# Causal prefix sums of the values moved from fp32 matmuls to split F32R matmuls, with their tiles, set-up and semaphores

A Trainium2 kernel in raw Bass, reviewed for correctness before it was run.

## The reference

~~~python
import numpy as np
import jax
import jax.numpy as jnp
def _softmax(x, axis=-1):
    return jax.nn.softmax(x, axis=axis)
def _gelu(x):
    return jax.nn.gelu(x, approximate=True)
def _silu(x):
    return jax.nn.silu(x)
def _sigmoid(x):
    return jax.nn.sigmoid(x)
def _layernorm(x, axis=-1, eps=1e-05):
    m = jnp.mean(x, axis=axis, keepdims=True)
    v = jnp.var(x, axis=axis, keepdims=True)
    return (x - m) / jnp.sqrt(v + eps)
def _scatter_add(tgt, idx, src, axis=0):
    return tgt.at[idx].add(src)
def _segment_sum(src, seg, n):
    return jax.ops.segment_sum(src, seg, n)
kernel_name = 'mk_seq_postln_d1_jaxref_r4_65d54b'
def setup_inputs(seed: int=0):
    np.random.seed(seed)
    _w = jnp.asarray
    def _L0_attn_setup():
        import jax, jax.numpy as jnp
        import numpy as np
        D_MODEL = 256
        N_HEAD = 16
        HEAD_DIM = D_MODEL // N_HEAD
        EPS = 1e-06
        B, T = (4, 256)
        def _eml(x, agg, eps=EPS):
            return jnp.log(jnp.abs(x) + eps) - jnp.log(agg + eps)
        def _split_heads(t):
            b, s, _ = t.shape
            return t.reshape(b, s, N_HEAD, HEAD_DIM).transpose(0, 2, 1, 3)
        key = jax.random.key(seed)
        k0, k1, k2, k3 = jax.random.split(key, 4)
        x = jax.random.normal(k0, (B, T, D_MODEL), dtype=jnp.float32)
        bound = 0.1 / np.sqrt(D_MODEL)
        w_qkv = jax.random.uniform(k1, (3 * D_MODEL, D_MODEL), jnp.float32, -bound, bound)
        w_ky = jax.random.uniform(k2, (D_MODEL, D_MODEL), jnp.float32, -bound, bound)
        w_proj = jax.random.uniform(k3, (D_MODEL, D_MODEL), jnp.float32, -bound, bound)
        return {'x': x, 'w_qkv': w_qkv, 'w_ky': w_ky, 'w_proj': w_proj}
    _L0_attn_in = _L0_attn_setup()
    def _L0_ffn_setup():
        import jax, jax.numpy as jnp
        import numpy as np
        D_IN, D_HID = (256, 1024)
        def _ternary(key, shape):
            return jax.random.randint(key, shape, -1, 2).astype(jnp.float32)
        def _tlin(x, w, s):
            return jnp.einsum('bsi,oi->bso', x, w) * s
        key = jax.random.key(seed)
        ks = jax.random.split(key, 12)
        inv = lambda fan: 1.0 / np.sqrt(fan).astype(np.float32)
        return {'x': jax.random.normal(ks[0], (4, 512, D_IN), dtype=jnp.float32), 'w1_w': _ternary(ks[1], (D_HID, D_IN)), 'w1_s': jax.random.uniform(ks[2], (D_HID,), dtype=jnp.float32) * inv(D_IN), 'w2_w': _ternary(ks[3], (D_HID, D_IN)), 'w2_s': jax.random.uniform(ks[4], (D_HID,), dtype=jnp.float32) * inv(D_IN), 'h1_w': _ternary(ks[5], (D_HID, D_HID)), 'h1_s': jax.random.uniform(ks[6], (D_HID,), dtype=jnp.float32) * inv(D_HID), 'h2_w': _ternary(ks[7], (D_HID, D_HID)), 'h2_s': jax.random.uniform(ks[8], (D_HID,), dtype=jnp.float32) * inv(D_HID), 'w3_w': _ternary(ks[9], (D_IN, D_HID)), 'w3_s': jax.random.uniform(ks[10], (D_IN,), dtype=jnp.float32) * inv(D_HID)}
    _L0_ffn_in = _L0_ffn_setup()
    _d = {'L0_attn_x': _L0_attn_in['x'], 'L0_attn_w_qkv': _L0_attn_in['w_qkv'], 'L0_attn_w_ky': _L0_attn_in['w_ky'], 'L0_attn_w_proj': _L0_attn_in['w_proj'], 'L0_ffn_w1_w': _L0_ffn_in['w1_w'], 'L0_ffn_w1_s': _L0_ffn_in['w1_s'], 'L0_ffn_w2_w': _L0_ffn_in['w2_w'], 'L0_ffn_w2_s': _L0_ffn_in['w2_s'], 'L0_ffn_h1_w': _L0_ffn_in['h1_w'], 'L0_ffn_h1_s': _L0_ffn_in['h1_s'], 'L0_ffn_h2_w': _L0_ffn_in['h2_w'], 'L0_ffn_h2_s': _L0_ffn_in['h2_s'], 'L0_ffn_w3_w': _L0_ffn_in['w3_w'], 'L0_ffn_w3_s': _L0_ffn_in['w3_s']}
    _x0 = _d['L0_attn_x']
    _d['L0_attn_x'] = jax.random.normal(jax.random.fold_in(jax.random.key(seed), 1), (8, 512, 256), dtype=_x0.dtype)
    del _x0
    return _d
def reference(L0_attn_x, L0_attn_w_qkv, L0_attn_w_ky, L0_attn_w_proj, L0_ffn_w1_w, L0_ffn_w1_s, L0_ffn_w2_w, L0_ffn_w2_s, L0_ffn_h1_w, L0_ffn_h1_s, L0_ffn_h2_w, L0_ffn_h2_s, L0_ffn_w3_w, L0_ffn_w3_s):
    def _L0_attn_ref(x, w_qkv, w_ky, w_proj):
        import jax, jax.numpy as jnp
        import numpy as np
        D_MODEL = 256
        N_HEAD = 16
        HEAD_DIM = D_MODEL // N_HEAD
        EPS = 1e-06
        B, T = (4, 256)
        def _eml(x, agg, eps=EPS):
            return jnp.log(jnp.abs(x) + eps) - jnp.log(agg + eps)
        def _split_heads(t):
            b, s, _ = t.shape
            return t.reshape(b, s, N_HEAD, HEAD_DIM).transpose(0, 2, 1, 3)
        b, t, _ = x.shape
        qkv = x @ w_qkv.T
        q, k, v = jnp.split(qkv, 3, axis=-1)
        q, k, v = (_split_heads(q), _split_heads(k), _split_heads(v))
        scale = 1.0 / np.sqrt(HEAD_DIM)
        L = jnp.einsum('bhqd,bhkd->bhqk', q, k) * scale
        mask = jnp.tril(jnp.ones((t, t), dtype=L.dtype))[None, None]
        k_y = _split_heads(x @ w_ky.T)
        L_y = jnp.einsum('bhqd,bhkd->bhqk', q, k_y) * scale
        agg = jnp.sum(jnp.exp(jnp.clip(L_y, -15.0, 15.0)) * mask, axis=-1, keepdims=True) + EPS
        r = _eml(L, agg)
        w = jax.nn.softplus(r) * mask
        A = w / (jnp.sum(w, axis=-1, keepdims=True) + EPS)
        out = jnp.einsum('bhqk,bhkd->bhqd', A, v)
        out = out.transpose(0, 2, 1, 3).reshape(b, t, D_MODEL)
        return out @ w_proj.T
    def _L0_ffn_ref(x, w1_w, w1_s, w2_w, w2_s, h1_w, h1_s, h2_w, h2_s, w3_w, w3_s):
        import jax, jax.numpy as jnp
        import numpy as np
        D_IN, D_HID = (256, 1024)
        def _ternary(key, shape):
            return jax.random.randint(key, shape, -1, 2).astype(jnp.float32)
        def _tlin(x, w, s):
            return jnp.einsum('bsi,oi->bso', x, w) * s
        h = jax.nn.silu(_tlin(x, w1_w, w1_s)) * _tlin(x, w2_w, w2_s)
        h = jax.nn.gelu(_tlin(h, h1_w, h1_s), approximate=False)
        h = jax.nn.gelu(_tlin(h, h2_w, h2_s), approximate=False)
        return _tlin(h, w3_w, w3_s)
    x = L0_attn_x
    x = _layernorm(x + _L0_attn_ref(x, L0_attn_w_qkv, L0_attn_w_ky, L0_attn_w_proj), axis=-1)
    x = _layernorm(x + _L0_ffn_ref(x, L0_ffn_w1_w, L0_ffn_w1_s, L0_ffn_w2_w, L0_ffn_w2_s, L0_ffn_h1_w, L0_ffn_h1_s, L0_ffn_h2_w, L0_ffn_h2_s, L0_ffn_w3_w, L0_ffn_w3_s), axis=-1)
    return x
_drawn_inputs = setup_inputs
def setup_inputs(seed=0):
    import zlib
    import numpy as np
    out = dict(_drawn_inputs(seed))
    spreads = {}
    factors = {'L0_attn_w_qkv': 8.0,
     'L0_attn_w_ky': 8.0,
     'L0_attn_w_proj': 8.0,
     'L0_ffn_w1_w': 8.0,
     'L0_ffn_w1_s': 8.0,
     'L0_ffn_w2_w': 8.0,
     'L0_ffn_w2_s': 8.0,
     'L0_ffn_h1_w': 8.0,
     'L0_ffn_h1_s': 8.0,
     'L0_ffn_h2_w': 8.0,
     'L0_ffn_h2_s': 8.0,
     'L0_ffn_w3_w': 8.0,
     'L0_ffn_w3_s': 8.0}
    for name, (base, spread) in spreads.items():
        noise = np.random.default_rng([zlib.crc32(name.encode()), seed]).standard_normal(out[name].shape)
        drawn = base * np.exp(spread * noise) if base else spread * noise
        out[name] = jnp.asarray(drawn.astype(out[name].dtype))
    for name, factor in factors.items():
        out[name] = (out[name] * factor).astype(out[name].dtype)
    return out
~~~

## The kernel before

This version passed the check below.

Parts that the change does not touch are left out, as marked.

~~~python
import math
from contextlib import ExitStack
import numpy as np
import concourse.bass as bass
from concourse import mybir
F32 = mybir.dt.float32
F32R = mybir.dt.float32r
I32 = mybir.dt.int32
ALU = mybir.AluOpType
ACT = mybir.ActivationFunctionType
AX = mybir.AxisListType
P = 128
BATCH, T, D = 8, 512, 256
H, HD = 16, 16
F = 1024
TI = T // P
DT = D // P
FT = F // P
HU = H // 2
PAIRS = HU // 2
UNITS = 2 * BATCH
SW = 32
QUAD = P // SW
ONE, EXP = HD, HD + 1
EPS = 1e-6
LN_EPS = 1e-5
CLIP = 15.0
FF_COLS = {}
# ... lines 29 to 32 left out
FF_TOTAL = _at
PIECE = 512
PIECES = FF_TOTAL // PIECE
STEPS = 4
LN_STEPS = 3 * TI + 1
ATT_STEPS = 4
CHUNKS = 3
BEATS = 2 * CHUNKS
LAG = BEATS + CHUNKS
CHUNK_TILES = (((0, 0),), ((0, 3), (P, 1)), ((0, 2),))
CHUNK_COLS = (512, 512, 256)
DIAGONALS = (1, 2, 1)
KEEP_FROM = (P, 0, P)
RING = 3
E_RING = 2
BANK_PAIRS = 3
FIRST_CHECK = 3
CHECK_BEATS = (0, 2, 3, 4)
EARLY = (0, CHUNKS)
CLIPS = (2, 3, 4, 6, 7, 8)
W_ZONE = 70 * 1024
F_RING = 4
LAYER_TILES = 4 * FT
class Unit:
    def __init__(self, batch, half):
        self.batch, self.half = batch, half
        self.index = 2 * batch + half
    def shift(self, n):
        half = self.half + n
        return Unit(self.batch + half // 2, half % 2)
def reach(engine, sem, value):
    if isinstance(value, int) and value <= 0:
        return
    engine.wait_ge(sem, value)
def reach_alone(engine, sem, value, passed):
    reach(engine, sem, value)
    engine.sem_inc(passed, 1)
def program(nc, a, x1, wf, out):
    with ExitStack() as ctx:
        to_the_end, until_y_ends, until_w_ends, second = {}, {}, {}, {}
        at = nc.sbuf_base + -nc.sbuf_base % 32
        END_ZONE, Y_ZONE, SHARED = 23 * 1024, 80 * 1024, 185 * 1024 - 128
        def place(zone, start, size):
            zone["at"], zone["end"] = start, start + size
        place(to_the_end, at, END_ZONE)
        place(until_y_ends, at + END_ZONE, Y_ZONE)
        place(until_w_ends, at + END_ZONE + SHARED - W_ZONE, W_ZONE)
        place(second, at + END_ZONE, SHARED)
        def put(zone, name, shape, dt):
            size = 4 * math.prod(shape[1:])
            here = zone["at"]
            zone["at"] = here + size + -size % 32
            assert zone["at"] <= zone["end"], name
            return nc.alloc_sbuf_tensor_at(name, shape, dt, offset=here)
        def kept(name, shape, dt=F32):
            return put(to_the_end, name, shape, dt)
        def of_y(name, shape, dt=F32):
            return put(until_y_ends, name, shape, dt)
        def of_w(name, shape, dt=F32):
            return put(until_w_ends, name, shape, dt)
        def of_ff(name, shape, dt=F32):
            return put(second, "f_" + name, shape, dt)
        def sem(name):
            return ctx.enter_context(nc.semaphore(name))
        score = ctx.enter_context(nc.psum_tensor("score_banks", [P, 2 * BANK_PAIRS, T], F32))
        acc = ctx.enter_context(nc.psum_tensor("acc_bank", [P, T], F32))
        misc = ctx.enter_context(nc.psum_tensor("misc_bank", [P, T], F32))
        w_in = of_y("w_in", [P, DT, 4, D])
        wp = kept("wp", [P, DT, D])
        ident = kept("ident", [P, P])
        tri = of_y("tri", [P, 2, P])
        keep = of_w("keep", [P, T + P], I32)
        count = kept("count", [P, TI])
        sum_exp = of_y("sum_exp", [P, SW])
        xq, xv = of_y("xq", [P, DT, T]), of_y("xv", [P, DT, T])
        xq_hi, xq_lo = of_y("xq_hi", [P, DT, T], F32R), of_y("xq_lo", [P, DT, T], F32R)
        w_hi, w_lo = of_y("w_hi", [P, DT, 2, D], F32R), of_y("w_lo", [P, DT, 2, D], F32R)
        q_full = [of_w(f"q_full{t}", [P, T]) for t in range(2)]
        ky_full, k_full, qc_full = of_y("ky_full", [P, T]), of_w("k_full", [P, T]), of_w("qc_full", [P, T])
        q_hi, q_lo = of_y("q_hi", [P, T], F32R), of_y("q_lo", [P, T], F32R)
        ky_hi, ky_lo = of_y("ky_hi", [P, T], F32R), of_y("ky_lo", [P, T], F32R)
        k_hi, k_lo = of_w("k_hi", [P, T], F32R), of_w("k_lo", [P, T], F32R)
        qc_hi, qc_lo = of_w("qc_hi", [P, T], F32R), of_w("qc_lo", [P, T], F32R)
        q_stack = [of_y(f"q_stack{g}", [P, T], F32R) for g in range(2)]
        qc_stack = [of_w(f"qc_stack{g}", [P, T], F32R) for g in range(2)]
        ky_stack = [of_y(f"ky_stack{g}", [P, 2, T], F32R) for g in range(2)]
        k_stack = [of_w(f"k_stack{g}", [P, 2, T], F32R) for g in range(2)]
        v_before = of_y("v_before", [P, TI - 1, HU, HD])
        v_aug = [of_w(f"v_aug{t}", [P, TI, HU, SW]) for t in range(2)]
        e_ring = of_y("e_ring", [P, E_RING, QUAD, T])
        w_ring = of_w("w_ring", [P, RING, QUAD, T])
        w_raw = e_ring[:].rearrange("p r h c -> p (r h c)")[:, 0:DT * 4 * D].rearrange("p (k n c) -> p k n c", k=DT, n=4)
        acc_copy = kept("acc_copy", [P, T])
        agg_eps = of_w("agg_eps", [P, TI, 2 * HU])
        c_cols = of_w("c_cols", [P, TI, 2 * HU])
        c_spread = of_w("c_spread", [P, TI, HU, HD])
        att_raw = kept("att_raw", [P, TI, H, HD + 1])
        base = kept("base", [P, TI, H])
        v_sum = of_w("v_sum", [P, TI, H, HD])
        base_v = kept("base_v", [P, TI, H, HD])
# ... lines 133 to 169 left out
        q_stacked = [sem(f"q_stacked{g}") for g in range(2)]
        ky_stacked = [sem(f"ky_stacked{g}") for g in range(2)]
        k_stacked = [sem(f"k_stacked{g}") for g in range(2)]
        qc_stacked = [sem(f"qc_stacked{g}") for g in range(2)]
        y_scores, w_scores = sem("y_scores"), sem("w_scores")
        exp_done, e_clipped, e_masked, e_summed = sem("exp_done"), sem("e_clipped"), sem("e_masked"), sem("e_summed")
        abs_done, ln_done, w_summed = sem("abs_done"), sem("ln_done"), sem("w_summed")
        acc_copied, acc_flipped = sem("acc_copied"), sem("acc_flipped")
        agg_kept, att_kept = sem("agg_kept"), sem("att_kept")
        cols_step = sem("cols_step")
        spread_ready, qc_made, qc_hi_made = sem("spread_ready"), sem("qc_made"), sem("qc_hi_made")
        base_made = sem("base_made")
        v_added = sem("v_added")
        v_sum_ready, v_sum_copied = sem("v_sum_ready"), sem("v_sum_copied")
        base_step, att_step = sem("base_step"), sem("att_step")
        turned, turned_kept = sem("turned"), sem("turned_kept")
        proj_ready, res_made = sem("proj_ready"), sem("res_made")
        ln_step, root_made = sem("ln_step"), sem("root_made")
        x1_stored = sem("x1_stored")
        piece_in = [sem(f"piece_in{t}") for t in range(2)]
        piece_split, piece_compared = sem("piece_split"), sem("piece_compared")
        differ_added, wf_copied = sem("differ_added"), sem("wf_copied")
        pool_passed, sp_passed, dve_passed = sem("pool_passed"), sem("sp_passed"), sem("dve_passed")
        norm_tiles = dict(passed=dve_passed, ln_step=ln_step, root_made=root_made, res=res, stats=stats, mv=mv, var_eps=var_eps,
                          minus_half=minus_half, rstd=rstd)
# ... lines 195 to 237 left out
        ALL, NONE = (0, 1, 2, 3, 4, 5), ()
# ... lines 239 to 255 left out
        def _(sp):
# ... lines 257 to 261 left out
            sp.dma_start(wp[:], a["wp"]).then_inc(consts_in, 16)
            sp.dma_start(tri[:], a["tri"]).then_inc(consts_in, 16)
            sp.dma_start(count[:], a["count"]).then_inc(consts_in, 16)
            def stack(to, place, src, g, stacked):
# ... lines 266 to 305 left out
            def load_feed_forward():
                sp.wait_ge(e_summed, BEATS * UNITS)
                sp.wait_ge(v_sum_ready, UNITS)
                sp.wait_ge(piece_compared, PIECES)
                sp.wait_ge(wf_copied, 16 * PIECES)
# ... lines 311 to 328 left out
            def store_chunk(c):
                reach_alone(sp, f_ln_step, LN_STEPS * c + LN_STEPS, sp_passed)
                sp.dma_start(out[c].rearrange("(i p) d -> p i d", p=P), f_res[:]).then_inc(stored, 16)
            def slot(k, y=True, project=True, w=ALL, next_x=None, output=None, norm=None, check=None, final=False, **_):
                if y and k.half == 0:
                    reach_alone(sp, v_ready, k.index, sp_passed)
# ... lines 335 to 380 left out
        def _(pool):
            for t in range(2):
                nc.gpsimd.memset(v_aug[t][:, :, :, HD:SW], 0.0)
            nc.gpsimd.memset(minus_half[:], -0.5)
            nc.gpsimd.memset(sum_exp[:], 0.0).then_inc(made_once, 1)
            pool.wait_ge(made_once, 1)
            for t in range(2):
                nc.gpsimd.memset(v_aug[t][:, :, :, ONE:ONE + 1], 1.0)
            nc.gpsimd.memset(sum_exp[:, EXP:EXP + 1], 1.0).then_inc(made_once, 1)
            def mask_e(k, t):
                reach_alone(pool, e_clipped, clipped(k, t), pool_passed)
                n = DIAGONALS[t % CHUNKS]
                tiles = e_ring[:, t % E_RING, :, 0:P * n].rearrange("p h (b c) -> p h b c", b=n)
                nc.gpsimd.affine_select(out=tiles, in_=tiles, compare_op=ALU.is_ge, fill=0.0, base=0,
                                        pattern=[[0, QUAD], [0, n], [1, P]], channel_multiplier=-1).then_inc(e_masked, 1)
            def ky_rest(u):
                reach_alone(pool, ky_hi_made, u.index + 1, pool_passed)
                nc.gpsimd.tensor_tensor(ky_lo[:], ky_full[:], ky_hi[:].bitcast(F32), ALU.subtract).then_inc(ky_lo_made, 1)
            def q_rest(u):
                reach_alone(pool, q_hi_made, u.index + 1, pool_passed)
                nc.gpsimd.tensor_tensor(q_lo[:], q_full[u.half][:], q_hi[:].bitcast(F32), ALU.subtract).then_inc(q_lo_made, 1)
            def k_rest(u):
                reach_alone(pool, k_hi_made, u.index + 1, pool_passed)
                nc.gpsimd.tensor_tensor(k_lo[:], k_full[:], k_hi[:].bitcast(F32), ALU.subtract).then_inc(k_lo_made, 1)
            def add_values(u):
                reach(pool, v_made, u.index + 1)
                reach_alone(pool, v_sum_ready, u.index, pool_passed)
                nc.gpsimd.tensor_copy(v_before[:, 0, :, :], v_aug[u.half][:, 0, :, 0:HD]).then_inc(v_added, 1)
                for i in range(1, TI - 1):
                    reach(pool, v_added, (TI - 1) * u.index + i)
                    nc.gpsimd.tensor_tensor(v_before[:, i, :, :], v_before[:, i - 1, :, :], v_aug[u.half][:, i, :, 0:HD],
                                            ALU.add).then_inc(v_added, 1)
            def base_times(b):
                reach(pool, v_sum_copied, 2 * (b + 1))
                reach(pool, base_made, 2 * (b + 1))
                reach(pool, turned, 2 * b)
                nc.gpsimd.tensor_tensor(base_v[:].rearrange("p i h d -> p (i h) d"), v_sum[:].rearrange("p i h d -> p (i h) d"),
                                        base[:].rearrange("p i h -> p (i h)").unsqueeze(2).to_broadcast([P, TI * H, HD]),
                                        ALU.mult).then_inc(base_step, 1)
                nc.gpsimd.tensor_tensor(base_sum[:], base[:], count[:].unsqueeze(2).to_broadcast([P, TI, H]),
                                        ALU.mult).then_inc(base_step, 1)
            def slot(k, y=True, project=True, divide=None, norm=None, final=False, **_):
                for t in range(BEATS):
                    if t == 0 and divide is not None:
                        base_times(divide)
                    if t == 4 and norm is not None and not final:
                        norm_root(nc, pool, norm, norm_tiles)
                    if y:
                        mask_e(k, t)
                    if t == 1 and project:
                        ky_rest(k.shift(1))
                    if t == 3 and project:
                        q_rest(k.shift(1))
                    if t == 4 and y:
                        k_rest(k)
                    if t == 5 and y:
                        add_values(k)
            q_rest(Unit(0, 0))
            ky_rest(Unit(0, 0))
            run(slot, pool.Fori)
            norm_root(nc, pool, BATCH - 2, norm_tiles)
            norm_root(nc, pool, BATCH - 1, norm_tiles)
            with pool.Fori(0, BATCH) as c:
                norm_root(nc, pool, c, f_norm)
        @block.scalar
        def _(act):
            nc.scalar.preload_act_table_set("natural_log_exp_and_others")
            def natural_order(n):
                act.wait_ge(kind_in[n], 16)
                for kt in range(DT):
                    for half in range(2):
                        m = slice(P * half, P * half + P)
                        nc.scalar.copy(w_in[:, kt, n, m].rearrange("p (q r d) -> p q r d", q=PAIRS, r=2),
                                       w_raw[:, kt, n, m].rearrange("p (r d q) -> p q r d", r=2, d=HD)).then_inc(kind_made, 1)
            def split_weights():
                act.wait_ge(kind_made, 3 * 2 * DT)
# ... lines 457 to 461 left out
            def q_keep(u):
                reach(act, q_ready, u.index + 1)
                reach(act, qc_made, u.index - 1)
                nc.scalar.mul(q_full[u.half][:], misc[:], HD ** -0.5).then_inc(q_made, 1)
            def q_halve(u):
                reach(act, q_made, u.index + 1)
# ... lines 468 to 470 left out
            def ky_keep(u):
                reach(act, ky_ready, u.index + 1)
                reach(act, ky_lo_made, u.index)
                nc.scalar.copy(ky_full[:], misc[:]).then_inc(ky_made, 1)
                for g in range(2):
                    reach(act, ky_stacked[g], 64 * u.index)
                reach(act, ky_made, u.index + 1)
                nc.scalar.copy(ky_hi[:], ky_full[:]).then_inc(ky_hi_made, 1)
            def k_keep(u):
                reach(act, k_ready, u.index + 1)
                reach(act, k_lo_made, u.index)
                nc.scalar.copy(k_full[:], misc[:]).then_inc(k_made, 1)
                for g in range(2):
                    reach(act, k_stacked[g], 64 * u.index)
                reach(act, k_made, u.index + 1)
                nc.scalar.copy(k_hi[:], k_full[:]).then_inc(k_hi_made, 1)
            def v_keep(u):
# ... lines 488 to 490 left out
                nc.scalar.copy(v_aug[u.half][:, :, :, 0:HD],
                               misc[:].rearrange("p (i h d) -> p i h d", i=TI, h=HU)).then_inc(v_made, 1)
            def exps(k, t):
                cols = CHUNK_COLS[t % CHUNKS]
# ... lines 495 to 510 left out
            def v_sum_keep(v):
# ... lines 512 to 514 left out
                nc.scalar.copy(v_sum[:, :, HU * v.half:HU * v.half + HU, :],
                               misc[:].rearrange("p (i h d) -> p i h d", i=TI, h=HU)).then_inc(v_sum_copied, 1)
            def turn_keep(b, ct):
                reach(act, turned, 2 * b + ct + 1)
                reach(act, proj_ready, 2 * b)
                nc.scalar.copy(att_t[:, ct, :], misc[:]).then_inc(turned_kept, 1)
            def copy_sums(k, g, sums):
                if sums[0]:
# ... lines 523 to 527 left out
            def keep_att(k, g, aggs):
# ... lines 529 to 536 left out
                heads = att_raw[:, :, HU * u.half:HU * u.half + HU, :].rearrange("p i (g r) c -> p i g r c", g=2)
                nc.scalar.copy(heads[:, :, m // CHUNKS, :, :], sums[:, :, :, 0:HD + 1]).then_inc(att_kept, 1)
            def piece_halve(k, s):
                n = STEPS * (k.index - FIRST_CHECK) + s - 1
# ... lines 541 to 554 left out
            def gelu(c, layer, m):
# ... lines 556 to 558 left out
                nc.scalar.activation(h_full[m % 2][:], f_bank[m % F_RING], ACT.Gelu,
                                     scale=scales[:, 1 + layer, m:m + 1]).then_inc(gelu_done, 1)
            def chunk(c, first):
                for m in range(FT):
                    gated(c, m)
# ... lines 564 to 566 left out
                for layer in (1, 2):
                    for m in range(FT):
# ... lines 569 to 575 left out
                        if layer == 2 and m in (3, 4):
                            f_turn_hi(c + 1, m - 3, f_turn)
            def slot(k, y=True, project=True, w=ALL, before=(True, True), next_x=None, output=None, check=None, final=False, **_):
                for t in range(BEATS):
                    sums = sums_of(t, y, w, before)
# ... lines 581 to 631 left out
        def _(dve):
            nc.vector.memset(differ_sum[:], 0.0).then_inc(differ_added, 1)
            nc.vector.memset(ones[:], 1.0).then_inc(ones_made, 1)
            def natural_order(n):
                dve.wait_ge(kind_in[n], 16)
                for kt in range(DT):
                    for half in range(2):
                        m = slice(P * half, P * half + P)
                        nc.vector.tensor_copy(w_in[:, kt, n, m].rearrange("p (q r d) -> p q r d", q=PAIRS, r=2),
                                              w_raw[:, kt, n, m].rearrange("p (r d q) -> p q r d", r=2, d=HD)).then_inc(kind_made, 1)
            def make_keep():
                dve.wait_ge(consts_in, 64)
                for at in range(0, T + P, P):
                    nc.vector.tensor_copy(keep[:, at:at + P], tri[:, min(at // (2 * P), 1), :]).then_inc(keep_made, 1)
                dve.wait_ge(keep_made, 5)
                nc.vector.tensor_scalar(keep[:], keep[:], 31, 31, ALU.logical_shift_left, ALU.arith_shift_right).then_inc(keep_made, 1)
                dve.wait_ge(keep_made, 6)
                nc.vector.tensor_scalar(keep[:], keep[:], 0x7FFFFFFF, None, ALU.bitwise_and).then_inc(keep_made, 1)
                dve.wait_ge(keep_made, 7)
            def split_weights():
                dve.wait_ge(w_hi_made, 1)
                nc.vector.tensor_tensor(w_lo[:], w_in[:, :, 0:2, :], w_hi[:].bitcast(F32), ALU.subtract).then_inc(w_lo_made, 1)
            def split_x(b):
                reach(dve, xq_hi_made, b + 1)
                nc.vector.tensor_tensor(xq_lo[:], xq[:], xq_hi[:].bitcast(F32), ALU.subtract).then_inc(xq_split, 1)
            def clip(k, t):
                cols = CHUNK_COLS[t % CHUNKS]
# ... lines 659 to 676 left out
            def keep_agg(k, g):
# ... lines 678 to 680 left out
                nc.vector.tensor_scalar(of_quad(agg_eps[:, :, HU:2 * HU], g), sums[:, :, :, EXP], EPS, EPS,
                                        ALU.add, ALU.add).then_inc(agg_kept, 1)
            def factors(v):
                start = 4 * v.index
                reach(dve, agg_kept, 2 * (v.index + 1))
                reach(dve, spread_ready, v.index)
                nc.vector.tensor_scalar(agg_eps[:, :, 0:HU], agg_eps[:, :, HU:2 * HU], EPS, None, ALU.add).then_inc(cols_step, 1)
                reach(dve, cols_step, start + 1)
                nc.vector.reciprocal(c_cols[:], agg_eps[:]).then_inc(cols_step, 1)
                reach(dve, cols_step, start + 2)
                nc.vector.tensor_copy(c_spread[:], c_cols[:, :, 0:HU].unsqueeze(3).to_broadcast([P, TI, HU, HD])).then_inc(cols_step, 2)
            def qc_make(v):
                reach(dve, spread_ready, v.index + 1)
                reach(dve, q_lo_made, v.index + 1)
                reach(dve, qc_lo_made, v.index)
                nc.vector.tensor_tensor(qc_full[:], misc[:], q_full[v.half][:], ALU.mult).then_inc(qc_made, 1)
                for g in range(2):
                    reach(dve, qc_stacked[g], 32 * v.index)
                reach(dve, qc_made, v.index + 1)
                nc.vector.tensor_copy(qc_hi[:], qc_full[:]).then_inc(qc_hi_made, 1)
                reach(dve, qc_hi_made, v.index + 1)
                nc.vector.tensor_tensor(qc_lo[:], qc_full[:], qc_hi[:].bitcast(F32), ALU.subtract).then_inc(qc_lo_made, 1)
            def normalise(b):
                add_base(b)
                divide_sums(b)
            def add_base(b):
# ... lines 707 to 712 left out
                nc.vector.scalar_tensor_tensor(out=att_den[:], in0=raw[:, :, ONE], scalar=EPS,
                                               in1=base_sum[:].rearrange("p i h -> p (i h)"),
                                               op0=ALU.add, op1=ALU.add).then_inc(att_step, 1)
                nc.vector.tensor_tensor(sums, sums, raw[:, :, 0:HD], ALU.add).then_inc(att_step, 1)
                reach(dve, att_step, start + 2)
                nc.vector.reciprocal(att_inv[:], att_den[:]).then_inc(att_step, 1)
            def divide_sums(b):
                sums = base_v[:].rearrange("p i h d -> p (i h) d")
                reach(dve, att_step, ATT_STEPS * b + 3)
                nc.vector.tensor_tensor(sums, sums,
                                        att_inv[:].unsqueeze(2).to_broadcast([P, TI * H, HD]), ALU.mult).then_inc(att_step, 1)
            def residual(b, half):
                reach(dve, xn_in, 16 * (b + 1))
                reach(dve, proj_ready, 2 * b + half + 1)
                two = slice(2 * half, 2 * half + 2)
                nc.vector.tensor_tensor(res[:, two, :], misc[:].rearrange("p (i d) -> p i d", i=2), res[:, two, :],
                                        ALU.add).then_inc(res_made, 1)
            def compare_piece(k, s):
                f, of = (k.index - FIRST_CHECK, s - 1) if s else (k.index - FIRST_CHECK - 1, STEPS - 1)
# ... lines 732 to 736 left out
                if of == STEPS - 1:
                    reach(dve, piece_compared, STEPS * (f + 1))
                    nc.vector.tensor_tensor(differ_sum[:], differ_sum[:], differ[:], ALU.add).then_inc(differ_added, 1)
            def sum_differences():
                dve.wait_ge(differ_summed, 1)
                nc.vector.tensor_reduce(ones[0:1, 0:1], misc[0:1, 0:STEPS], AX.X, ALU.add).then_inc(total_made, 1)
                dve.wait_ge(total_made, 1)
                nc.vector.tensor_copy(inexact[0:1, 0:1], ones[0:1, 0:1]).then_inc(inexact_made, 1)
            def f_turn_lo(c, ct, banks):
                dve.wait_ge(f_turned_hi, 2 * c + ct + 1)
                nc.vector.tensor_tensor(xt_lo[:, ct, :], banks[ct], xt_hi[:, ct, :].bitcast(F32),
                                        ALU.subtract).then_inc(f_turned_lo, 1)
            def lo(c, n, hi_buf, lo_buf):
                m = n % FT
# ... lines 751 to 875 left out
        def _(pe):
# ... lines 877 to 881 left out
            def project_t(u, kind, x, done):
                m = slice(P * u.half, P * u.half + P)
                for kt in range(DT):
                    mm = nc.tensor.matmul(misc[:], w_in[:, kt, kind, m], x[:, kt, :], start=kt == 0, stop=kt == DT - 1)
                mm.then_inc(done, 1)
            def project_split(u, kind, done, kts=range(DT)):
                m = slice(P * u.half, P * u.half + P)
# ... lines 889 to 893 left out
                if DT - 1 in kts:
                    mm.then_inc(done, 1)
            def q_proj(u, kts=range(DT)):
                if 0 in kts:
# ... lines 898 to 908 left out
            def v_proj(u):
# ... lines 910 to 912 left out
                for i in range(TI):
                    tok = slice(P * i, P * i + P)
                    for kt in range(DT):
                        mm = nc.tensor.matmul(misc[:, tok], xv[:, kt, tok], w_in[:, kt, 3, m], start=kt == 0, stop=kt == DT - 1)
                mm.then_inc(v_ready, 1)
            def scores(t, pair, left, right):
                for at, j in CHUNK_TILES[t % CHUNKS]:
# ... lines 920 to 933 left out
            def scores_w(k, t, y):
# ... lines 935 to 941 left out
                scores(t, w_pair, k_stack[g], qc_stack[g]).then_inc(w_scores, 1)
            def sum_keys(t, at_ring, ring, stationary, first, last):
                for at, j in CHUNK_TILES[t % CHUNKS]:
                    for r in range(QUAD):
# ... lines 946 to 948 left out
            def sum_exps(k, t, alone):
                reach(pe, e_masked, y_beat(k, t) + 1)
                if t % CHUNKS == 0:
                    reach(pe, acc_copied, 2 * k.index + t // CHUNKS)
                sum_keys(t, t % E_RING, e_ring, lambda j, r: sum_exp[:], True, alone).then_inc(e_summed, 1)
            def sum_weights(k, t, alone):
                u, m = weights_of(k, t)
                reach(pe, ln_done, 2 * w_beat(k, t) + 2)
                reach(pe, v_made, u.index + 1)
                if alone and t % CHUNKS == 0:
                    reach(pe, acc_copied, 2 * k.index + t // CHUNKS)
                sum_keys(t, t % RING, w_ring, lambda j, r: v_aug[u.half][:, j, QUAD * (m // CHUNKS) + r, :], alone, True).then_inc(w_summed, 1)
            def flip_sums(k, g, sums):
                n = 2 * k.index + g
# ... lines 963 to 967 left out
                take_misc(*readers)
                reach(pe, acc_copied, n + 1)
                for i in range(TI):
                    mm = nc.tensor.transpose(misc[:, P * i:P * i + P], acc_copy[:, P * i:P * i + P], ident[:])
                mm.then_inc(acc_flipped, 1)
            def spread_c(v):
                take_misc((qc_made, v.index + 1))
                reach(pe, cols_step, 4 * (v.index + 1))
                for i in range(TI):
                    mm = nc.tensor.transpose(misc[:, P * i:P * i + P],
                                             c_spread[:, i, :, :].rearrange("p h d -> p (h d)"), ident[:])
                mm.then_inc(spread_ready, 1)
            def sum_values(v):
                take_misc((v_sum_copied, v.index + 1))
                reach(pe, v_made, v.index + 1)
                values = v_aug[v.half][:, :, :, 0:HD]
                nc.tensor.matmul(misc[:], tri[:, 0, :], values.rearrange("p i h d -> p (i h) d"), start=True, stop=False)
            def sum_prefixes(v):
                reach(pe, v_added, (TI - 1) * (v.index + 1))
                nc.tensor.matmul(misc[:, P:T], tri[:, 1, :], v_before[:].rearrange("p i h d -> p (i h d)"), start=False,
                                 stop=True).then_inc(v_sum_ready, 1)
            def turn(b, ct):
                take_misc((turned_kept, 2 * b + ct + 1))
                reach(pe, att_step, ATT_STEPS * (b + 1))
                for i in range(TI):
                    mm = nc.tensor.transpose(misc[:, P * i:P * i + P], att[:, i, P * ct:P * ct + P], ident[:])
                mm.then_inc(turned, 1)
            def project_out(b, half):
                take_misc((res_made, 2 * b + half + 1))
                reach(pe, turned_kept, 2 * (b + 1))
                for i2 in range(2):
                    i = 2 * half + i2
                    tok = slice(P * i, P * i + P)
                    for ct in range(DT):
                        mm = nc.tensor.matmul(misc[:, D * i2:D * i2 + D], att_t[:, ct, tok], wp[:, ct, :],
                                              start=ct == 0, stop=ct == DT - 1)
                mm.then_inc(proj_ready, 1)
            def sum_differences():
                take_misc((total_made, 1))
                pe.wait_ge(ones_made, 1)
                pe.wait_ge(differ_added, PIECES // STEPS + 1)
                nc.tensor.matmul(misc[0:1, 0:STEPS], ones[:, 1:2], differ_sum[:], start=True, stop=True).then_inc(differ_summed, 1)
            def f_turn_x(c, banks):
                pe.wait_ge(f_turn_in, 16 * c + 16)
                for ct in range(DT):
                    for i in range(TI):
                        mm = nc.tensor.transpose(banks[ct][:, P * i:P * i + P], x_turn[:, i, P * ct:P * ct + P], ident[:])
                    mm.then_inc(f_turned, 1)
            def both(dt, out, weight, hi, lo, first, last, weight_left=True):
                for n, half in enumerate((hi, lo)):
                    left, right = (weight, half) if weight_left else (half, weight)
                    mm = nc.tensor.matmul(out, left.bitcast(dt), right.bitcast(dt), start=first and n == 0, stop=last and n == 1)
                return mm
            def attention_tail(layer, m):
# ... lines 1022 to 1025 left out
                if (layer, m) in ((0, 6), (0, 7)):
                    project_out(BATCH - 1, m - 6)
            def chunk(dt, c, first):
                pe.wait_ge(f_turned_lo, 2 * c + 2)
                for m in range(FT):
                    for n, name in enumerate(("w1", "w2")):
# ... lines 1032 to 1035 left out
                        for kt in range(DT):
                            mm = both(dt, f_bank[g % F_RING], f_w[name][:, kt, P * m:P * m + P],
                                      xt_hi[:, kt, :], xt_lo[:, kt, :], kt == 0, kt == DT - 1)
                        mm.then_inc(f_ready, 1)
                for layer, (name, hi, lo) in enumerate((("h1", ha_hi, ha_lo), ("h2", hb_hi, hb_lo))):
                    pe.wait_ge(f_w_in[name], 16)
                    for m in range(FT):
# ... lines 1043 to 1047 left out
                        for kt in range(FT):
                            if m == 0:
                                pe.wait_ge(h_split, 3 * FT * c + FT * layer + kt + 1)
                            mm = both(dt, f_bank[m % F_RING], f_w[name][:, kt, P * m:P * m + P],
                                      hi[:, kt, :], lo[:, kt, :], kt == 0, kt == FT - 1)
                        mm.then_inc(f_ready, 1)
                        if first:
                            attention_tail(layer, m)
# ... lines 1056 to 1063 left out
                for i in range(TI):
# ... lines 1065 to 1070 left out
                    if i % 2:
                        mm.then_inc(f_out_ready, 1)
            def feed_forward(dt, readers):
                misc_readers[:] = readers
# ... lines 1075 to 1077 left out
            def slot(k, y=True, project=True, w=ALL, before=(True, True), output=None, norm=None, first_in_loop=False, total=False,
# ... lines 1079 to 1081 left out
                for t in range(BEATS):
# ... lines 1083 to 1091 left out
                        spread_c(k.shift(-1))
                    if t == 3 and project:
                        q_proj(k.shift(1), (0,))
                    if t == 4 and (y or 0 in w) and not final:
                        flip_sums(k, 0, (y, 0 in w))
                    if t == 5 and y:
                        v_proj(k)
                    if sums[0]:
                        sum_exps(*last, not sums[1])
                    if t in w:
                        scores_w(k, t, y)
                    if t == 0 and 3 in w:
                        sum_prefixes(k.shift(-1))
                    if t == 3 and project:
                        q_proj(k.shift(1), (1,))
                    if t == 2 and final:
                        reach(pe, abs_done, 2 * w_beat(k, 1) + 1)
                        f_turn_x(0, f_out)
                    if t == 3 and total:
                        sum_differences()
                    if t == 1 and project:
                        ky_proj(k.shift(1))
                    if t in (2, 3) and output is not None:
                        turn(output, t - 2)
                    if t == 2 and norm is not None:
                        project_out(norm, 1)
                    if t == 4 and y:
                        k_proj(k)
                    if t == 5 and output is not None:
                        project_out(output, 0)
                    if sums[1]:
                        sum_weights(*last, not sums[0])
            pe.wait_ge(kind_made, 3 * 2 * DT)
            pe.wait_ge(w_lo_made, 1)
            q_proj(Unit(0, 0))
            ky_proj(Unit(0, 0))
            pe.wait_ge(kind_in[3], 16)
            pe.wait_ge(consts_in, 64)
            pe.wait_ge(made_once, 2)
            run(slot, pe.Fori)
            readers = list(misc_readers)
            pe.wait_ge(abs_done, 2 * BEATS * UNITS)
            pe.wait_ge(inexact_made, 1)
            bits = pe.value_load(inexact[0:1, 0:1], min_val=0)
            with pe.If(bits == 0):
                feed_forward(F32R, readers)
            with pe.Else():
                feed_forward(F32, readers)
def norm_statistics(nc, dve, b, s):
    for half in range(2):
        norm_rows(nc, b, half, s)
# ... lines 1143 to 1146 left out
def norm_aggregate(nc, dve, b, s):
# ... lines 1148 to 1151 left out
    reach(dve, s["ln_step"], base + 2 * TI)
    nc.vector.tensor_scalar(s["var_eps"][:], s["mv"][:, :, 1], LN_EPS, None, ALU.add).then_inc(s["ln_step"], 1)
def norm_root(nc, pool, b, s):
    reach(pool, s["ln_step"], LN_STEPS * b + 2 * TI + 1)
    nc.gpsimd.tensor_tensor(s["rstd"][:], s["var_eps"][:], s["minus_half"][:], ALU.pow).then_inc(s["root_made"], 1)
def norm_apply(nc, dve, b, s):
    reach(dve, s["root_made"], b + 1)
    for i in range(TI):
        nc.vector.tensor_scalar(s["res"][:, i, :], s["res"][:, i, :], s["mv"][:, i, 0:1], s["rstd"][:, i:i + 1],
                                ALU.subtract, ALU.mult).then_inc(s["ln_step"], 1)
def build(nc, a, out):
    x1 = nc.dram_tensor("x1", [BATCH, P, TI, D], F32, kind="Internal").ap()
    wf = nc.dram_tensor("wf_copy", [PIECES, P, PIECE], F32, kind="Internal").ap()
    program(nc, a, x1, wf, out)
def kernel(L0_attn_x, L0_attn_w_qkv, L0_attn_w_ky, L0_attn_w_proj, L0_ffn_w1_w, L0_ffn_w1_s, L0_ffn_w2_w,
# ... lines 1167 to 1193 left out
    a = {n[3:]: nc.dram_tensor(n, v.shape, mybir.dt.from_np(v.dtype), kind="ExternalInput").ap() for n, v in arrays.items()}
    out = nc.dram_tensor("out", (BATCH, T, D), F32, kind="ExternalOutput").ap()
# ... lines 1196 to 1198 left out
~~~

## The change

The running sums of V over earlier tokens were formed by fp32 matmuls against `tri`, with GpSimd first adding up whole token blocks into `v_before`. The new version has GpSimd split each unit's values into an F32R high part and a rest. TensorE then multiplies both halves by an F32R copy of the 0/1 triangles, and a zero-stride moving operand adds each block to every later block. This removes the serial block additions on GpSimd and replaces fp32 matmuls with F32R ones at nearly fp32 accuracy. The attention zone grows by 4 KiB for the new tiles, and VectorE makes `tri_r` once during set-up.

~~~diff
--- before.py
+++ after.py
@@ -70,9 +70,9 @@
 def program(nc, a, x1, wf, out):
     with ExitStack() as ctx:
         to_the_end, until_y_ends, until_w_ends, second = {}, {}, {}, {}
         at = nc.sbuf_base + -nc.sbuf_base % 32
-        END_ZONE, Y_ZONE, SHARED = 23 * 1024, 80 * 1024, 185 * 1024 - 128
+        END_ZONE, Y_ZONE, SHARED = 23 * 1024, 84 * 1024, 185 * 1024 - 128
         def place(zone, start, size):
             zone["at"], zone["end"] = start, start + size
         place(to_the_end, at, END_ZONE)
         place(until_y_ends, at + END_ZONE, Y_ZONE)
@@ -99,9 +99,9 @@
         misc = ctx.enter_context(nc.psum_tensor("misc_bank", [P, T], F32))
         w_in = of_y("w_in", [P, DT, 4, D])
         wp = kept("wp", [P, DT, D])
         ident = kept("ident", [P, P])
-        tri = of_y("tri", [P, 2, P])
+        tri, tri_r = of_y("tri", [P, 2, P]), of_y("tri_r", [P, 2, P], F32R)
         keep = of_w("keep", [P, T + P], I32)
         count = kept("count", [P, TI])
         sum_exp = of_y("sum_exp", [P, SW])
         xq, xv = of_y("xq", [P, DT, T]), of_y("xv", [P, DT, T])
@@ -116,9 +116,9 @@
         q_stack = [of_y(f"q_stack{g}", [P, T], F32R) for g in range(2)]
         qc_stack = [of_w(f"qc_stack{g}", [P, T], F32R) for g in range(2)]
         ky_stack = [of_y(f"ky_stack{g}", [P, 2, T], F32R) for g in range(2)]
         k_stack = [of_w(f"k_stack{g}", [P, 2, T], F32R) for g in range(2)]
-        v_before = of_y("v_before", [P, TI - 1, HU, HD])
+        v_hi, v_lo = of_y("v_hi", [P, TI, HU * HD], F32R), of_y("v_lo", [P, TI, HU * HD], F32R)
         v_aug = [of_w(f"v_aug{t}", [P, TI, HU, SW]) for t in range(2)]
         e_ring = of_y("e_ring", [P, E_RING, QUAD, T])
         w_ring = of_w("w_ring", [P, RING, QUAD, T])
         w_raw = e_ring[:].rearrange("p r h c -> p (r h c)")[:, 0:DT * 4 * D].rearrange("p (k n c) -> p k n c", k=DT, n=4)
@@ -178,9 +178,9 @@
         agg_kept, att_kept = sem("agg_kept"), sem("att_kept")
         cols_step = sem("cols_step")
         spread_ready, qc_made, qc_hi_made = sem("spread_ready"), sem("qc_made"), sem("qc_hi_made")
         base_made = sem("base_made")
-        v_added = sem("v_added")
+        v_hi_made, v_lo_made = sem("v_hi_made"), sem("v_lo_made")
         v_sum_ready, v_sum_copied = sem("v_sum_ready"), sem("v_sum_copied")
         base_step, att_step = sem("base_step"), sem("att_step")
         turned, turned_kept = sem("turned"), sem("turned_kept")
         proj_ready, res_made = sem("proj_ready"), sem("res_made")
@@ -401,16 +401,16 @@
                 nc.gpsimd.tensor_tensor(q_lo[:], q_full[u.half][:], q_hi[:].bitcast(F32), ALU.subtract).then_inc(q_lo_made, 1)
             def k_rest(u):
                 reach_alone(pool, k_hi_made, u.index + 1, pool_passed)
                 nc.gpsimd.tensor_tensor(k_lo[:], k_full[:], k_hi[:].bitcast(F32), ALU.subtract).then_inc(k_lo_made, 1)
-            def add_values(u):
+            def split_values(u):
+                values = v_aug[u.half][:, :, :, 0:HD]
+                hi, lo = (half[:].rearrange("p i (h d) -> p i h d", h=HU) for half in (v_hi, v_lo))
                 reach(pool, v_made, u.index + 1)
                 reach_alone(pool, v_sum_ready, u.index, pool_passed)
-                nc.gpsimd.tensor_copy(v_before[:, 0, :, :], v_aug[u.half][:, 0, :, 0:HD]).then_inc(v_added, 1)
-                for i in range(1, TI - 1):
-                    reach(pool, v_added, (TI - 1) * u.index + i)
-                    nc.gpsimd.tensor_tensor(v_before[:, i, :, :], v_before[:, i - 1, :, :], v_aug[u.half][:, i, :, 0:HD],
-                                            ALU.add).then_inc(v_added, 1)
+                nc.gpsimd.tensor_copy(hi, values).then_inc(v_hi_made, 1)
+                reach(pool, v_hi_made, u.index + 1)
+                nc.gpsimd.tensor_tensor(lo, values, hi.bitcast(F32), ALU.subtract).then_inc(v_lo_made, 1)
             def base_times(b):
                 reach(pool, v_sum_copied, 2 * (b + 1))
                 reach(pool, base_made, 2 * (b + 1))
                 reach(pool, turned, 2 * b)
@@ -433,9 +433,9 @@
                         q_rest(k.shift(1))
                     if t == 4 and y:
                         k_rest(k)
                     if t == 5 and y:
-                        add_values(k)
+                        split_values(k)
             q_rest(Unit(0, 0))
             ky_rest(Unit(0, 0))
             run(slot, pool.Fori)
             norm_root(nc, pool, BATCH - 2, norm_tiles)
@@ -640,8 +640,9 @@
                         nc.vector.tensor_copy(w_in[:, kt, n, m].rearrange("p (q r d) -> p q r d", q=PAIRS, r=2),
                                               w_raw[:, kt, n, m].rearrange("p (r d q) -> p q r d", r=2, d=HD)).then_inc(kind_made, 1)
             def make_keep():
                 dve.wait_ge(consts_in, 64)
+                nc.vector.tensor_copy(tri_r[:], tri[:]).then_inc(made_once, 1)
                 for at in range(0, T + P, P):
                     nc.vector.tensor_copy(keep[:, at:at + P], tri[:, min(at // (2 * P), 1), :]).then_inc(keep_made, 1)
                 dve.wait_ge(keep_made, 5)
                 nc.vector.tensor_scalar(keep[:], keep[:], 31, 31, ALU.logical_shift_left, ALU.arith_shift_right).then_inc(keep_made, 1)
@@ -976,17 +977,22 @@
                 for i in range(TI):
                     mm = nc.tensor.transpose(misc[:, P * i:P * i + P],
                                              c_spread[:, i, :, :].rearrange("p h d -> p (h d)"), ident[:])
                 mm.then_inc(spread_ready, 1)
+            def sum_half(half, first, last):
+                nc.tensor.matmul(misc[:], tri_r[:, 0, :], half[:].rearrange("p i c -> p (i c)"), start=first, stop=False)
+                for i in range(TI - 1):
+                    later = misc[:, P * (i + 1):T].rearrange("p (n c) -> p n c", c=P)
+                    mm = nc.tensor.matmul(later, tri_r[:, 1, :], half[:, i:i + 1, :].to_broadcast([P, TI - 1 - i, P]),
+                                          start=False, stop=last and i == TI - 2)
+                return mm
             def sum_values(v):
                 take_misc((v_sum_copied, v.index + 1))
-                reach(pe, v_made, v.index + 1)
-                values = v_aug[v.half][:, :, :, 0:HD]
-                nc.tensor.matmul(misc[:], tri[:, 0, :], values.rearrange("p i h d -> p (i h) d"), start=True, stop=False)
-            def sum_prefixes(v):
-                reach(pe, v_added, (TI - 1) * (v.index + 1))
-                nc.tensor.matmul(misc[:, P:T], tri[:, 1, :], v_before[:].rearrange("p i h d -> p (i h d)"), start=False,
-                                 stop=True).then_inc(v_sum_ready, 1)
+                reach(pe, v_hi_made, v.index + 1)
+                sum_half(v_hi, True, False)
+            def sum_rests(v):
+                reach(pe, v_lo_made, v.index + 1)
+                sum_half(v_lo, False, True).then_inc(v_sum_ready, 1)
             def turn(b, ct):
                 take_misc((turned_kept, 2 * b + ct + 1))
                 reach(pe, att_step, ATT_STEPS * (b + 1))
                 for i in range(TI):
@@ -1100,9 +1106,9 @@
                         sum_exps(*last, not sums[1])
                     if t in w:
                         scores_w(k, t, y)
                     if t == 0 and 3 in w:
-                        sum_prefixes(k.shift(-1))
+                        sum_rests(k.shift(-1))
                     if t == 3 and project:
                         q_proj(k.shift(1), (1,))
                     if t == 2 and final:
                         reach(pe, abs_done, 2 * w_beat(k, 1) + 1)
@@ -1126,9 +1132,9 @@
             q_proj(Unit(0, 0))
             ky_proj(Unit(0, 0))
             pe.wait_ge(kind_in[3], 16)
             pe.wait_ge(consts_in, 64)
-            pe.wait_ge(made_once, 2)
+            pe.wait_ge(made_once, 3)
             run(slot, pe.Fori)
             readers = list(misc_readers)
             pe.wait_ge(abs_done, 2 * BEATS * UNITS)
             pe.wait_ge(inexact_made, 1)
~~~

## The check

The check is the build for the chip, then a run in the instruction-level simulator with its race detector on. The run must end, and the outputs must be finite and agree with the reference within bounds. The ways it can end:

A. it passes
B. a data race: two accesses to the same memory (SBUF, PSUM or DRAM) that nothing orders, a PSUM bank conflict among them
C. a semaphore race: a wait that different increments can meet, or an increment or clear that is not ordered with a wait and can change what the wait sees
D. deadlock or hang: instructions wait on each other for ever, whether the build finds the cycle, the simulator stops, or the run times out
E. NaN or inf turns up in an output or on the way
F. wrong values: finite, but they differ from the reference by more than the check allows
G. a read of memory that was never written or still holds another tile's data, or an access out of bounds
H. the build refuses the kernel: no space, an operand or instruction that the hardware rules do not allow, or a check of the builder such as low-precision accumulation
I. the chip stops the program with an error

## The review, before the run

**Least trusted: `made_once`.** Before the change only GpSimd raised it. The `sum_exp` memset gives the first increment, `pool.wait_ge(made_once, 1)` follows, and the memset of column `EXP` gives the second.

That wait has a job. It orders the zero memset of `v_aug[t][:, :, :, HD:SW]` before the 1.0 memset of column `ONE`. It likewise orders `sum_exp[:]` before `sum_exp[:, EXP:EXP + 1]`.

The change adds a second producer on another engine: `nc.vector.tensor_copy(tri_r[:], tri[:]).then_inc(made_once, 1)`. In `make_keep`, VectorE waits only for `consts_in` 64 before it. Nothing orders this increment after GpSimd's wait, or after GpSimd's first increment.

- The value 1 can therefore mean "the zero memsets are done" or "`tri_r` is done".
- If VectorE comes first, GpSimd passes with its zero memsets still in flight. The overlapping writes to `v_aug` and `sum_exp` then have no order.
- In time GpSimd probably wins, because a few small memsets are set against DMAs with a fixed cost of about 2 µs (the Trainium skill, "DMA: Bandwidth & Descriptors"). That is timing and not an ordering edge, so a race detector should still object.
- TensorE's `pe.wait_ge(made_once, 3)` is sound, since 2 + 1 = 3 needs all three increments.
- Contrast `kind_made`, which has two `natural_order` producers, on ScalarE and VectorE. Its visible waits are all for the full 12, so no partial count is ambiguous. The wait for 1 on `made_once` is a partial count.

**`v_hi` and `v_lo`.** `split_values(u)` writes both after `v_made` ≥ u+1 and `v_sum_ready` ≥ u, so TensorE has finished the previous unit. `v_lo` waits for `v_hi_made`. TensorE reads `v_hi` after `v_hi_made` ≥ v+1 and `v_lo` after `v_lo_made` ≥ v+1. Each is raised once per unit. Safe.

**Deadlock.** The split of unit k runs at beat 5 of slot k and needs the sums of unit k-1, which finish at beat 0 of slot k. There is no cycle. `make_keep` waits only for loads and its own steps.

**`v_aug` reuse.** The last GpSimd read now ends at `v_lo_made`. TensorE observes that before `v_sum_ready`, as it did `v_added`. Dropping TensorE's `v_made` wait is covered through `v_hi_made`, and `sum_weights` keeps its own.

**PSUM `misc`.** One `start=True` matmul covers all 512 columns. The other seven accumulate into columns already written, and only the last has `stop`. This follows the accumulation rule in the Trainium skill, "PSUM — Partial Sum Buffer". The group spans `sum_values` and `sum_rests`, as it did before.

**Arithmetic.** Block i reaches blocks i+1 to 3: output `[P, 3-i, P]` against the broadcast `half[:, i:i+1, :]`. This equals the old `v_before` sums. The triangles hold 0 and 1, so they are exact in F32R, and high plus rest keeps the values accurate.

**Space.** `tri_r` adds 1024 bytes, `v_hi` and `v_lo` add 4096, and dropping `v_before` frees 1536. The net 3584 fits the extra 4096. The Y zone ends at 84 KiB past `END_ZONE`, while the W zone starts at 115 KiB minus 128 bytes.

**Reuse by the feed-forward weights.** `load_feed_forward` waits for `v_sum_ready` ≥ UNITS, which follows every read of `v_hi`, `v_lo` and `tri_r`.

**Operands.** `values` and `hi` have three free dimensions, and `i` and `h` merge. Both matmul operands are F32R, written by F32R-output instructions. A GpSimd copy into F32R is new here, but GpSimd already writes F32R in `ky_rest`. All 512 columns of `v_hi` and `v_lo` are written before they are read.

Chances: A 10%, B 6%, C 75%, D 2%, E 0.5%, F 2%, G 0.5%, H 3.5%, I 0.5%.

Forecast: C

## The result

The version failed with a semaphore race.

~~~text
SemaphoreRace: DVE (I-2738) increments semaphore 100:made_once from 2 to 3 and is not ordered after Pool (I-999)'s wait for it >= 1, which can be met by Pool (I-997) (incremented it to 1) and also by this update: on hardware the wait may pass after either.
~~~

## The repair

A later version passed the same check. Against the failing version:

~~~diff
--- before.py
+++ after.py
@@ -173,19 +173,19 @@
         qc_stacked = [sem(f"qc_stacked{g}") for g in range(2)]
         y_scores, w_scores = sem("y_scores"), sem("w_scores")
         exp_done, e_clipped, e_masked, e_summed = sem("exp_done"), sem("e_clipped"), sem("e_masked"), sem("e_summed")
         abs_done, ln_done, w_summed = sem("abs_done"), sem("ln_done"), sem("w_summed")
         acc_copied, acc_flipped = sem("acc_copied"), sem("acc_flipped")
         agg_kept, att_kept = sem("agg_kept"), sem("att_kept")
         cols_step = sem("cols_step")
         spread_ready, qc_made, qc_hi_made = sem("spread_ready"), sem("qc_made"), sem("qc_hi_made")
         base_made = sem("base_made")
-        v_hi_made, v_lo_made = sem("v_hi_made"), sem("v_lo_made")
+        v_hi_made, v_lo_made, tri_made = sem("v_hi_made"), sem("v_lo_made"), sem("tri_made")
         v_sum_ready, v_sum_copied = sem("v_sum_ready"), sem("v_sum_copied")
         base_step, att_step = sem("base_step"), sem("att_step")
         turned, turned_kept = sem("turned"), sem("turned_kept")
         proj_ready, res_made = sem("proj_ready"), sem("res_made")
         ln_step, root_made = sem("ln_step"), sem("root_made")
         x1_stored = sem("x1_stored")
         piece_in = [sem(f"piece_in{t}") for t in range(2)]
         piece_split, piece_compared = sem("piece_split"), sem("piece_compared")
         differ_added, wf_copied = sem("differ_added"), sem("wf_copied")
@@ -635,19 +635,19 @@
             def natural_order(n):
                 dve.wait_ge(kind_in[n], 16)
                 for kt in range(DT):
                     for half in range(2):
                         m = slice(P * half, P * half + P)
                         nc.vector.tensor_copy(w_in[:, kt, n, m].rearrange("p (q r d) -> p q r d", q=PAIRS, r=2),
                                               w_raw[:, kt, n, m].rearrange("p (r d q) -> p q r d", r=2, d=HD)).then_inc(kind_made, 1)
             def make_keep():
                 dve.wait_ge(consts_in, 64)
-                nc.vector.tensor_copy(tri_r[:], tri[:]).then_inc(made_once, 1)
+                nc.vector.tensor_copy(tri_r[:], tri[:]).then_inc(tri_made, 1)
                 for at in range(0, T + P, P):
                     nc.vector.tensor_copy(keep[:, at:at + P], tri[:, min(at // (2 * P), 1), :]).then_inc(keep_made, 1)
                 dve.wait_ge(keep_made, 5)
                 nc.vector.tensor_scalar(keep[:], keep[:], 31, 31, ALU.logical_shift_left, ALU.arith_shift_right).then_inc(keep_made, 1)
                 dve.wait_ge(keep_made, 6)
                 nc.vector.tensor_scalar(keep[:], keep[:], 0x7FFFFFFF, None, ALU.bitwise_and).then_inc(keep_made, 1)
                 dve.wait_ge(keep_made, 7)
             def split_weights():
                 dve.wait_ge(w_hi_made, 1)
@@ -1127,19 +1127,20 @@
                         project_out(output, 0)
                     if sums[1]:
                         sum_weights(*last, not sums[0])
             pe.wait_ge(kind_made, 3 * 2 * DT)
             pe.wait_ge(w_lo_made, 1)
             q_proj(Unit(0, 0))
             ky_proj(Unit(0, 0))
             pe.wait_ge(kind_in[3], 16)
             pe.wait_ge(consts_in, 64)
-            pe.wait_ge(made_once, 3)
+            pe.wait_ge(made_once, 2)
+            pe.wait_ge(tri_made, 1)
             run(slot, pe.Fori)
             readers = list(misc_readers)
             pe.wait_ge(abs_done, 2 * BEATS * UNITS)
             pe.wait_ge(inexact_made, 1)
             bits = pe.value_load(inexact[0:1, 0:1], min_val=0)
             with pe.If(bits == 0):
                 feed_forward(F32R, readers)
             with pe.Else():
                 feed_forward(F32, readers)
~~~

## Which parts matter

Each of these was run through the same check:

- only the part of the repair at lines 182 to 182 (from `v_hi_made, v_lo_made = sem("v_hi_made"), sem("v_lo_made")`) of the failing version: failed with a semaphore race, as before
- the repair without its part at lines 644 to 644 (from `nc.vector.tensor_copy(tri_r[:], tri[:]).then_inc(made_once, 1)`) of the failing version: failed with a semaphore race, as before
- the repair without its part at lines 1136 to 1136 (from `pe.wait_ge(made_once, 3)`) of the failing version: deadlocked ("DeadlockException: Deadlock detected! / simulate(): machine quiescent with 21 timeline(s) still parked — deadlock: /   core 0 I-1009: parked on SemWait { wait: SyncWait { sync_type: semaphore, id: 141, ant_name: Some("e_clipped"), wait_mode: sem_ge_imm, wait_value: Some(2), wait_reg: None }, receive_overhead_ns: 8 }")

## Why

The fault is one line in `make_keep`: `nc.vector.tensor_copy(tri_r[:], tri[:]).then_inc(made_once, 1)`. It gives `made_once` a second producer on another engine, while GpSimd still waits for a partial count of that semaphore.

In code order GpSimd does three things with `made_once`:

1. It raises the count with `nc.gpsimd.memset(sum_exp[:], 0.0).then_inc(made_once, 1)`.
2. It waits with `pool.wait_ge(made_once, 1)`.
3. It raises the count again with the memset of column `EXP`.

Before the change GpSimd made both increments shown. The second stands after the wait in GpSimd's own stream, so only the first could meet it. The value 1 meant that the zero memset of `sum_exp` was done.

After the change VectorE adds its own 1. The only wait shown before it in `make_keep` is `dve.wait_ge(consts_in, 64)`, which says nothing of where GpSimd is. The value 1 can now come from the memset or from the `tri_r` copy.

The tool's message fits this. Pool (I-997) took the count to 1 and Pool (I-999) waited for 1. DVE (I-2738) took it "from 2 to 3". So in the simulated run GpSimd won and VectorE came third. The checker objects because no edge makes that order hold: "on hardware the wait may pass after either". TensorE's `pe.wait_ge(made_once, 3)` is not the complaint, since 3 needs all three increments.

The repair gives the copy its own semaphore, and its three parts play different roles:

- **Line 182** only declares `tri_made`. Alone it failed with the same race.
- **Line 644** moves VectorE's increment to `tri_made` and removes the race. The repair without it failed as before.
- **Line 1136** makes TensorE's waits agree with the new counts: `made_once` for 2 and `tri_made` for 1. It does not act on the race but is needed once line 644 is in. Without it the kernel deadlocked.

That deadlock is a missing increment rather than a cycle. TensorE's wait for 3 stands before `run(slot, pe.Fori)`. With VectorE's increment gone, the only increments of `made_once` shown are GpSimd's two, both placed before GpSimd's own `run(slot, pool.Fori)`. They have happened, the count stays at 2, and nothing remains to raise it. TensorE never enters its slots.

The printed wait, `e_clipped` for 2, is downstream. It fits GpSimd's `mask_e`, which follows the score work TensorE never does. The lines that raise `e_clipped` are left out, and 20 of the 21 parked timelines are not printed.

This cures the fault rather than silencing the check. GpSimd's wait for 1 can again be met only by its own memset, and the `tri_r` copy keeps an explicit edge to TensorE. The split into `v_hi` and `v_lo`, the broadcast matmuls in `sum_half` and the larger Y zone have nothing to do with it, since they are unchanged in the version that passed.

The runs do not settle whether TensorE needs the `tri_made` wait by itself, because line 1136 was tested as one part. Another repair would keep the shared semaphore and place `dve.wait_ge(made_once, 2)` before the copy. GpSimd's second increment follows its wait, so the order would hold (not run).

## On a chip

The tool message says that on hardware GpSimd's wait may pass after either increment, so it could pass on VectorE's copy while the zero memsets are unfinished. Whether that would spoil `v_aug` or `sum_exp` is not shown: the Trainium skill's "GPSIMD Engine Reference" states a stale-read hazard for partitions a different Q7 core wrote, while each pair of memsets here covers the same partitions, and VectorE must also win a race against GpSimd's first memsets.

## The review in hindsight

The forecast was right, and the step that decided it was asking what each value of `made_once` proves: "The value 1 can therefore mean "the zero memsets are done" or "`tri_r` is done"." Holding the partial wait for 1 against the total wait for 3 separated the faulty wait from the sound one. It also rightly refused to count likely timing as an order; the message shows GpSimd did win in the run, and the check still failed.

One point is stated too strongly. "The overlapping writes to `v_aug` and `sum_exp` then have no order" holds for the semaphore edge. Yet both writes of each pair come from GpSimd in program order on the same partitions, and the review did not weigh that. The harm in the data was less certain than the race on the semaphore.

## What to carry to other kernels

When a change adds an increment to an existing semaphore, list every wait on it, not only the one whose total was raised. For each wait for less than the total, check whether an increment outside the intended ones can come before them and meet it; ordering that increment after the wait is one way to rule this out. A separate semaphore for the new producer removed the race here, but the old total had to go back as well: leaving the wait at 3 turned the race into a deadlock.
